# A change to a kernel

A Trainium2 kernel in raw Bass. Each change is traced through the code before it is run; then its result is given, and at the end why.

## The inputs

From the reference program:

~~~python
kernel_name = 'mk_adaln_attn_ffn_d1_seqx_r4_ac83b5'
~~~

The reference program's inputs, by name, type and shape:

~~~text
x: float32 [2, 1024, 256]
cond_8: float32 [2, 8]
L0_cond_W_base: float32 [256, 256]
L0_cond_b_base: float32 [256]
L0_cond_As: float32 [8, 16, 256]
L0_cond_Bs: float32 [8, 256, 16]
L0_attn_in_proj_w: float32 [1024, 256]
L0_attn_out_proj_w: float32 [256, 512]
L0_attn_conv_w_f: float32 [512, 4]
L0_attn_conv_b_f: float32 [512]
L0_attn_x_proj_w_f: float32 [48, 512]
L0_attn_dt_proj_w_f: float32 [512, 16]
L0_attn_dt_proj_b_f: float32 [512]
L0_attn_A_log_f: float32 [512, 16]
L0_attn_D_f: float32 [512]
L0_attn_conv_w_r: float32 [512, 4]
L0_attn_conv_b_r: float32 [512]
L0_attn_x_proj_w_r: float32 [48, 512]
L0_attn_dt_proj_w_r: float32 [512, 16]
L0_attn_dt_proj_b_r: float32 [512]
L0_attn_A_log_r: float32 [512, 16]
L0_attn_D_r: float32 [512]
L0_cond2_weight: float32 [8, 256, 256]
L0_cond2_mask: float32 [256, 256]
L0_cond2_bias: float32 [256]
L0_ffn_Wg: float32 [256, 8]
L0_ffn_bg: float32 [8]
L0_ffn_W1: float32 [8, 256, 1024]
L0_ffn_W2: float32 [8, 1024, 256]
L0_ffn_W3: float32 [8, 256, 1024]
~~~

## The kernel

This version passes the check below. Parts that the changes do not touch are left out, as marked.

~~~python
from contextlib import ExitStack
import numpy as np
import concourse.bass as bass
from concourse import mybir
F = mybir.dt.float32
I32 = mybir.dt.int32
U32 = mybir.dt.uint32
ALU = mybir.AluOpType
ACT = mybir.ActivationFunctionType
AX = mybir.AxisListType
NB, T, C = 2, 1024, 256
DI, NS, RK, KC = 512, 16, 16, 4
XD = RK + 2 * NS
E, H = 8, 1024
NTT = NB * T // 128
NT = (2 * NB * T + E * 127) // 128
PAD = KC - 1
NQ, NA = 2 * NB, 2 * NTT
TPB = T // 128
SL, TH = 64, T // 2
NU = NQ * SL
OWN = (3, 7, 10, 14, 17, 21, 24, 28, 31)
NR, ND, NH, NP, KD, LAG, EV, NW = 3, 3, 3, 3, 6, 2, 4, 3
def at(q, s):
    return q * SL + s
STEP_AT = {3: (0, 0, 1), 22: (0, 1, 0), 36: (0, 1, 1), 54: (1, 0, 0), at(1, 3): (1, 0, 1),
# ... lines 27 to 29 left out
CONV_SLOTS = {1: (24, 26, 30, 32, 38, 40, 44, 46),
              2: (at(1, 10), at(1, 12), at(1, 16), at(1, 18), at(1, 24), at(1, 26), at(1, 30), at(1, 32)),
              3: (at(1, 59), at(1, 61), at(2, 21), at(2, 23), at(2, 27), at(2, 29), at(2, 36), at(2, 38))}
CONV_AT = {9 + 2 * m_: (0, m_, 1) for m_ in range(4)}
CONV_AT |= {i: (q_, g // 2, g % 2) for q_, slots in CONV_SLOTS.items() for g, i in enumerate(slots)}
XD_AT = {19: (0, 1), 50: (1, 0), 52: (1, 1), at(1, 38): (2, 0), at(1, 40): (2, 1), at(2, 42): (3, 0), at(2, 44): (3, 1)}
AHEAD = 8
KEEP_AT = {i + AHEAD + 1: q_ for i, (q_, h_) in XD_AT.items() if h_}
X1_AT = {0: (0, 1, 0), 1: (0, 1, 1), 56: (1, 0, 0), 57: (1, 0, 1), 59: (1, 1, 0), 60: (1, 1, 1)}
IN_AT = {5 + m_: (0, m_, 1) for m_ in range(4)}
IN_AT |= {i: (1, k // 2, k % 2) for k, i in enumerate((62, 63, at(1, 1), at(1, 2), at(1, 5), at(1, 6), at(1, 8), at(1, 9)))}
GATE_AT = {at(1, 44): (0, 1, 0), at(1, 45): (0, 1, 1), at(1, 49): (0, 1, 2), at(1, 50): (0, 1, 3),
           at(2, 3): (0, 0, 0), at(2, 4): (0, 0, 1), at(2, 8): (0, 0, 2), at(2, 9): (0, 0, 3),
           at(3, 30): (1, 1, 0), at(3, 31): (1, 1, 1), at(3, 35): (1, 1, 2), at(3, 36): (1, 1, 3)}
GATES = list(GATE_AT.values())
LATE_AT = {at(2, 57): 0, at(2, 61): 1, at(3, 6): 2, at(3, 10): 3}
YG_AT = {g + 3: x for g, x in GATE_AT.items() if g + 3 < NU}
XT_AT = {at(1, 56): (0, 1), at(2, 15): (0, 0), at(3, 42): (1, 1), at(3, 55): (1, 0)}
XT_NO = {(0, 1): 2, (0, 0): 3, (1, 1): 4, (1, 0): 5}
OUT_AT = {at(1, 55): (0, 1, 0), at(1, 56): (0, 1, 1), at(2, 14): (0, 0, 0), at(2, 15): (0, 0, 1),
          at(3, 41): (1, 1, 0), at(3, 42): (1, 1, 1)}
TILE_AT = {at(2, 49): (0, 4), at(2, 53): (0, 5), at(2, 62): (0, 6), at(3, 2): (0, 7),
           at(3, 11): (0, 0), at(3, 15): (0, 1), at(3, 19): (0, 2), at(3, 23): (0, 3),
           at(3, 46): (1, 4), at(3, 50): (1, 5), at(3, 54): (1, 6), at(3, 58): (1, 7)}
TILES = list(TILE_AT.values()) + [(1, i) for i in range(4)]
TILE_NO = {x: k for k, x in enumerate(TILES)}
ROUTE = ["ed", "idx", "oh0", "oh1", "mm", "dn", "rc", "wt", "tot"] + [f"cs{e}" for e in range(E)] + [
# ... lines 57 to 59 left out
RT = {name: k + 1 for k, name in enumerate(ROUTE)}
def build(nc, d, out):
    ctx = ExitStack()
    with ctx:
        def sb(name, shape, dt=F):
            return ctx.enter_context(nc.sbuf_tensor(name, shape, dt))
        def sem(name):
            return ctx.enter_context(nc.semaphore("s_" + name))
        class Arena:
            def __init__(self, tensor):
                self.tensor, self.at = tensor, 0
            def view(self, *shape):
                n = int(np.prod(shape))
                v = self.tensor[:, self.at:self.at + n]
                self.at += n
                if len(shape) == 1:
                    return v
                names = [f"d{i}" for i in range(len(shape))]
                return v.rearrange(f"p ({' '.join(names)}) -> p {' '.join(names)}", **dict(zip(names[1:], shape[1:])))
        Y = [ctx.enter_context(nc.psum_tensor(f"ps_y{j}", [128, TH], F)) for j in range(2)]
        DU = ctx.enter_context(nc.psum_tensor("ps_du", [128, TH], F))
        U = ctx.enter_context(nc.psum_tensor("ps_u", [128, TH], F))
        DE = [ctx.enter_context(nc.psum_tensor(f"ps_de{k}", [128, TH], F)) for k in range(2)]
        P2 = [ctx.enter_context(nc.psum_tensor(f"ps{i}", [128, 512], F)) for i in range(2)]
        PS = Y + [DU, U] + DE + P2
        X_dram = nc.dram_tensor("X_scratch", (NB * T, C), F, kind="Internal").ap()
        bc_dram = nc.dram_tensor("bc_scratch", (NB * 2, 2 * NS, T), F, kind="Internal").ap()
        arena = sb("arena", [128, 42 * T + 8 * PAD])
        am = Arena(arena)
        X = [am.view(2, T) for _ in range(NB)]
        xp = am.view(4, T + 2 * PAD)
        xc = [am.view(4, T) for _ in range(2)]
        dt, ya = am.view(KD, TH), am.view(4, T)
        sc1, cdiag = am.view(2, TH), am.view(2, 4, 128)
        ring = am.view(NR, 2, 2, TH)
        dA, hh, hc = am.view(ND, TH), am.view(NH, 2, TH), am.view(NP, 2, TH)
# ... lines 96 to 108 left out
        opT = sb("opT", [128, 4, C])
        cw = sb("cw", [128, 2, 4, KC])
        cb = sb("cb", [128, 2, 4])
        xpT = sb("xpT", [128, 2, 4, XD])
        dtT = sb("dtT", [RK, 2, DI])
        dtb = sb("dtb", [128, 2, 4])
        Al = sb("Al", [128, 2, 4, NS])
        An = sb("An", [128, 2, 4, NS])
        Dd = sb("Dd", [128, 2, 4])
        wg = sb("wg", [128, 2, E])
        b2c = sb("b2c", [128, 2])
        condb = sb("condb", [128, NB, E])
        wbot = sb("wbot", [128, NB, 2, C])
        stg = sb("stg", [128, 2, 3, C])
        hlast = sb("hlast", [128, 4, NS])
        diag = sb("diag", [128, 4, 128])
        mx = sb("mx", [128, NTT, E])
        mi = sb("mi", [128, NTT, E], U32)
        warmed = sb("warmed", [128, 1])
        ones_r, bias2, bgr = rows[:, 0:128], rows[:, 128:128 + C], rows[:, 128 + C:128 + C + E]
        rv = Arena(wmT[:, :, :, :].rearrange("p b k o -> p (b k o)"))
        iot, triu, ones, lane, tile_no, ids, dump = (
            rv.view(NTT, E), rv.view(128), rv.view(128), rv.view(128), rv.view(NT), rv.view(NA), rv.view(1))
        HB = [slice(0, 512), slice(512, 1024)]
        af = Arena(arena)
        w1, w3 = af.view(NW, 2, H), af.view(NW, 2, H)
        w2 = af.view(NW, 8, C)
        xi = af.view(3, C)
        xw = af.view(2, C)
        xsT = af.view(2, 2, 128)
        sg = af.view(2, 512)
        hT = af.view(2, 8, 128)
        yo = af.view(3, C)
        oh0, oh1, mm, tot, cs, pa, pt = (af.view(NTT, E) for _ in range(7))
        idxf, wt = af.view(NTT, 2), af.view(2, NTT)
        ed, dn = af.view(NTT), af.view(NTT)
        tl, tend, tst, bse, cf = (af.view(E) for _ in range(5))
        cmpt, eif = af.view(NT, E), af.view(NT)
        posf, lof, hif = af.view(2, NTT), af.view(NA), af.view(NA)
        posi, loi, hii = (af.view(NA).bitcast(I32) for _ in range(3))
        tli = af.view(E).bitcast(I32)
        eid, tok, dest = (af.view(NT).bitcast(I32) for _ in range(3))
        hot, hit, rhs = af.view(NA, 128), af.view(NA, NT), af.view(NA, 2, NT)
        inv, tokf, desf = af.view(2, NT), af.view(NT), af.view(NT)
        l_w0, l_x0, l_ip, l_w, l_w2c, l_x, l_rc = (sem("l_" + n) for n in ("w0", "x0", "ip", "w", "w2c", "x", "rc"))
        l_late = sem("l_late")
        l_dump, l_bc = sem("l_dump"), sem("l_bc")
        l_ring = [sem(f"l_ring{k}") for k in range(NR)]
        l_st = [sem(f"l_st{k}") for k in range(2 + 4)]
        l_w13 = [sem(f"l_w13_{k}") for k in range(NW)]
        l_w2 = [sem(f"l_w2_{k}") for k in range(NW)]
        l_xi = [sem(f"l_xi{k}") for k in range(3)]
        l_add = sem("l_add")
        W0, W1, WX, WL = 4 * 16, 9 * 16, 2 * 16, 4 * 16
        full = [sem(f"full{p}") for p in range(8)]
        freed = [sem(f"freed{p}") for p in range(8)]
        dv_bss, pe_wm, dv_wm, dv_An, ac_A, gp_dz, gp_pad, gp_dw = (
            sem(n) for n in ("bss", "pwm", "wm", "An", "A", "dz", "pad", "gdw"))
        ac_cv0, dv_cv, ac_xc, ac_cd, ac_sp, ac_se, ac_ln, gp_dt = (
            sem(n) for n in ("cv0", "cv", "xc", "cd", "sp", "se", "ln", "dt"))
        ac_dA, dv_du, gp_du, dv_u, gp_u, dv_sA, dv_sB, ac_hl, gp_hc, pe_y = (
            sem(n) for n in ("dA", "du", "gdu", "u", "gu_", "sA", "sB", "hl", "hc", "y"))
        dv_hc, dv_hl = sem("dhc"), sem("dhl")
        ac_dgD, pe_D, ac_ev = (sem(n) for n in ("dgD", "D", "ev"))
        ac_z = sem("z")
        ac_X, ac_XT, pe_lg, dv_mx, dv_lg, gp_sB = (sem(n) for n in ("X", "XT", "lg", "mx", "lgt", "gsB"))
        dv_rt, ac_ex, pe_rx, gp_rw, pe_inv = (sem(n) for n in ("rt", "ex", "rx", "rw", "inv"))
        dv_xw, pe_tx, ac_xT, pe_gu, ac_sg, dv_hm, pe_yy, ac_yo = (
            sem(n) for n in ("xw", "tx", "xT", "gu", "sg", "hm", "yy", "yo"))
        def whole(t):
            return t[tuple(slice(None) for _ in t.shape)]
        def unit(i):
            q, s = divmod(i, SL)
            return q, s // 32, s // 16 % 2, s % 16
        def width_at(q, th, m):
            return (8 * q + 4 * th + m) % KD
        def own(i):
            return i % 32 in OWN
        def owned(i):
            return i // 32 * len(OWN) + sum(k <= i % 32 for k in OWN)
        def cols_of(q, th):
            return slice(th * TH, th * TH + TH) if q % 2 == 0 else slice(T - th * TH - TH, T - th * TH)
        def nth_sum(q, th, m):
            return 8 * q + 4 * th + m + 1
        def has_x(e, q, m, h):
            if q == 0 and h == 0:
                e.wait_ge(ac_xc, m + 1)
            else:
                is_read(e, ("cv", q, m, 1 - h if q % 2 else h))
        def tile_buffers(b, i):
            return i % 2, stg[:, i % 2, 0, :], stg[:, i % 2, 1, :], stg[:, i % 2, 2, :]
        place, turns, taken, early_turns = {}, [0] * 8, [0] * 8, []
        def is_full(e, name):
            p, k = place[name]
            e.wait_ge(full[p], k)
            return p
        def is_read(e, name):
            p, k = place[name]
            e.wait_ge(freed[p], k)
        blk = ctx.enter_context(nc.Block())
        @blk.tensor
        def _(e):
            def take(name, banks):
                p = min(banks, key=lambda c: taken[c])
                taken[p] = len(place) + 1
                if turns[p]:
                    e.wait_ge(freed[p], turns[p])
                turns[p] += 1
                place[name] = (p, turns[p])
                return p
            def is_free(name):
                p, k = place[name]
                e.wait_ge(freed[p], k)
            early, both_side = [2, 3, 4, 5, 6, 7], [6, 7]
            def x1(b, h, m, banks):
                if b:
                    e.wait_ge(l_x, 16)
                p = take(("x1", b, m, h), banks)
                for k in range(2):
                    t = e.matmul(PS[p][:, :], wmT[:, b, k, m * 128:m * 128 + 128], X[b][:, k, HB[h]],
                                 start=(k == 0), stop=(k == 1))
                t.then_inc(full[p], 1)
            def in_proj(b, m, h, banks):
                for mm_ in range(2):
                    is_free(("x1", b, mm_, h))
                p = take(("in", b, m, h), banks)
                for k in range(2):
                    t = e.matmul(PS[p][:, :], ipT[:, k, m * 128:m * 128 + 128], X[b][:, k, HB[h]],
                                 start=(k == 0), stop=(k == 1))
                t.then_inc(full[p], 1)
            def x_rows(q, h, banks, ks=(0, 1, 2, 3)):
                if ks[0] == 0:
                    take(("xd", q, h), banks)
                p = place["xd", q, h][0]
                for k in ks:
                    has_x(e, q, k, h)
                    t = e.matmul(PS[p][0:XD, :], xpT[:, q % 2, k, :], xc[q % 2][:, k, HB[h]], start=(k == 0),
                                 stop=(k == 3))
                if ks[-1] == 3:
                    t.then_inc(full[p], 1)
            def conv(q, m, h, ks, banks):
# ... lines 250 to 255 left out
                for k in ks:
                    f = (2 * PAD - k if q % 2 else k) + h * 512
                    t = e.matmul(PS[p][:, :], cdiag[:, m % 2, k, :], xp[:, m, f:f + 512], start=(k == 0),
                                 stop=(k == KC - 1))
                if ks[-1] == KC - 1:
                    t.then_inc(full[p], 1)
            def step_width(q, th, m, banks):
                is_free(("xd", q, th))
                p = take(("dt", q, th, m), banks)
                e.matmul(PS[p][:, :], dtT[:, q % 2, m * 128:m * 128 + 128], xd[0:RK, HB[th]], start=True,
                         stop=True).then_inc(full[p], 1)
            def second_weight(b, g):
                if (b, g) == (0, 0):
                    e.wait_ge(l_w2c, 32)
                    e.wait_ge(gp_dw, 1)
                if g == 0:
                    take(("wb", b), [b])
                p = place["wb", b][0]
                t = e.matmul(PS[p][:, :], dgw[:, b * E + g, :], ya[:, g // 2, (g % 2) * 512:(g % 2) * 512 + 512],
                             start=(g == 0), stop=(g == E - 1))
                if g == E - 1:
                    t.then_inc(full[p], 1)
            def gate(b, h, m, banks):
                p = take(("z", b, h, m), banks)
                for k in range(2):
                    t = e.matmul(PS[p][:, :], ipT[:, k, DI + m * 128:DI + m * 128 + 128], X[b][:, k, HB[h]],
                                 start=(k == 0), stop=(k == 1))
                t.then_inc(full[p], 1)
            def out_block(b, h, mo, banks, ks=(0, 1, 2, 3)):
# ... lines 285 to 287 left out
                for k in ks:
                    if (b, h) == (1, 0):
                        e.wait_ge(dv_lg, k + 1)
                    else:
                        is_free(("z", b, h, k))
                    t = e.matmul(PS[p][:, :], opT[:, k, mo * 128:mo * 128 + 128], ya[:, k, HB[h]],
# ... lines 294 to 309 left out
            def tile_T(b, i, banks):
                sX = tile_buffers(b, i)[1]
                e.wait_ge(ac_X, TILE_NO[b, i] + 1)
                p = take(("XT", b, i), banks)
                for k in range(2):
                    t = e.transpose(PS[p][:, k * 128:k * 128 + 128], sX[:, k * 128:k * 128 + 128], ident[:, :])
                t.then_inc(full[p], 1)
            def tile_lg(b, i):
                sT, p = tile_buffers(b, i)[3], place["XT", b, i][0]
                e.wait_ge(ac_XT, TILE_NO[b, i] + 1)
                for k in range(2):
                    e.matmul(PS[p][:, 0:E], sT[:, k * 128:k * 128 + 128], wg[:, k, :], start=(k == 0), stop=False)
                e.matmul(PS[p][:, 0:E], ones_r, bgr, start=False, stop=True).then_inc(pe_lg, 1)
            def add(i):
                q, th, pr, n = unit(i)
                for j in range(2):
                    m = 2 * pr + j
                    if n == 0:
                        if i >= 16:
                            qe, the, pre, _ = unit(i - 16)
                            if qe == 3 and the:
                                e.wait_ge(dv_lg, 2 * pre + j + 1)
                            else:
                                e.wait_ge(ac_ev, nth_sum(qe, the, 2 * pre + j))
                        e.wait_ge(ac_dgD, i // 16 * 2 + j + 1)
# ... lines 335 to 365 left out
            for m in range(2):
                step_width(0, 0, m, early)
            for g in range(4, E):
                second_weight(0, g)
# ... lines 370 to 376 left out
            def side_work(i):
                side = both_side
                for w in range(2):
                    if i - w in STEP_AT:
                        q, th, pr = STEP_AT[i - w]
                        step_width(q, th, 2 * pr + w, side)
                if i in CONV_AT:
                    conv(*CONV_AT[i], (0, 1), side)
# ... lines 385 to 410 left out
            def last_x2(i):
                cols = slice(i * 128, i * 128 + 128)
                p = take(("x2", 1, i), [2, 3, 6, 7])
                for k in range(2):
                    e.matmul(PS[p][:, 0:C], X[1][:, k, cols], wbot[:, 1, k, :], start=(k == 0), stop=False)
                e.matmul(PS[p][:, 0:C], ones_r, bias2, start=False, stop=True)
                for k in range(2):
                    t = e.transpose(PS[p][:, C + k * 128:C + k * 128 + 128], X[1][:, k, cols], ident[:, :])
                t.then_inc(full[p], 1)
            for i in range(NU + LAG):
                if i < NU:
                    side_work(i)
                if i >= LAG:
                    add(i - LAG)
            out_block(1, 0, 1, both_side, (0, 1))
            for k in (2, 3):
# ... lines 427 to 446 left out
            def warm(n):
                for _ in range(n):
                    e.matmul(PS[5][:, :], ident[:, :], opT[:, 0:2, :].rearrange("p k o -> p (k o)"), start=True,
                             stop=True)
# ... lines 451 to 468 left out
            def tx(i):
                e.wait_ge(dv_xw, i + 1)
                if i:
                    e.wait_ge(ac_xT, i)
                else:
                    e.wait_ge(dv_rt, RT["inv"])
                for k in range(2):
                    t = e.transpose(PS[4][:, k * 128:k * 128 + 128], xw[:, i % 2, k * 128:k * 128 + 128], ident[:, :])
                t.then_inc(pe_tx, 1)
# ... lines 478 to 491 left out
            def yy(i):
                e.wait_ge(l_w2[i % NW], 16 * (i // NW + 1))
                if i:
                    e.wait_ge(ac_yo, i)
                for k in range(8):
                    if k % 4 == 0:
                        e.wait_ge(dv_hm, 2 * i + k // 4 + 1)
                    t = e.matmul(PS[7][:, 0:C], hT[:, i % 2, k, :], w2[:, i % NW, k, :], start=(k == 0), stop=(k == 7))
                t.then_inc(pe_yy, 1)
# ... lines 501 to 510 left out
        def _(e):
            def x1(b, h):
                for m in range(2):
                    p = is_full(e, ("x1", b, m, h))
                    if m == 0:
                        is_full(e, ("x1", b, 1, h))
                    e.activation(X[b][:, m, HB[h]], PS[p][:, :], ACT.Identity, bias=bb[:, m:m + 1]).then_inc(freed[p], 1)
            def in_proj(b, m, h):
                p = is_full(e, ("in", b, m, h))
                if b:
                    for half in range(2):
                        is_full(e, ("cv", 1, m, half))
                e.activation(xp[:, m, PAD + h * 512:PAD + h * 512 + 512], PS[p][:, :], ACT.Copy).then_inc(freed[p], 1)
            def first_conv(m):
                is_read(e, ("in", 0, m, 0))
                e.activation(xc[0][:, m, HB[0]], xp[:, m, 0:TH], ACT.Identity, bias=cb[:, 0, m:m + 1],
                             scale=cw[:, 0, m, 0:1]).then_inc(ac_cv0, 1)
            def first_silu(m):
                e.wait_ge(dv_cv, 3 * (m + 1))
                e.activation(xc[0][:, m, HB[0]], xc[0][:, m, HB[0]], ACT.Silu).then_inc(ac_xc, 1)
            def conv_diag(q, m):
                if m >= 2 or q >= 1:
                    is_full(e, ("cv", q, m - 2, 1) if m >= 2 else ("cv", q - 1, m + 2, 1))
                for k in range(KC):
                    t = e.activation(cdiag[:, m % 2, k, :], ident[:, :], ACT.Copy, scale=cw[:, q % 2, m, k:k + 1])
                t.then_inc(ac_cd, 1)
            def silu(q, m, h):
                p = is_full(e, ("cv", q, m, h))
                if q >= 2:
                    e.wait_ge(pe_D, 8 * (q - 1))
                    e.wait_ge(dv_du, 4 * (q - 1))
                    e.wait_ge(gp_du, 4 * (q - 1))
                x = PS[p][:, ::-1] if q % 2 else PS[p][:, :]
                e.activation(xc[q % 2][:, m, HB[1 - h if q % 2 else h]], x, ACT.Silu,
                             bias=cb[:, q % 2, m:m + 1]).then_inc(freed[p], 1)
            def x_rows(q, h):
                p = is_full(e, ("xd", q, h))
                if q:
                    e.wait_ge(l_bc, 16 * q + 16)
                    for m in range(4):
                        is_full(e, ("dt", q - 1, 1, m))
                e.activation(xd[:, HB[h]], PS[p][0:XD, :], ACT.Copy).then_inc(freed[p], 1)
            def step_width(q, th, m):
                k = 8 * q + 4 * th + m
                if k >= KD:
                    e.wait_ge(ac_dA, 16 * ((k - KD) // 2) + 16)
                    e.wait_ge(gp_du if m % 2 else dv_du, (k - KD) // 2 + 1)
                p = is_full(e, ("dt", q, th, m))
                bias = dtb[:, q % 2, m:m + 1]
                e.activation(dt[:, width_at(q, th, m), :], PS[p][:, :], ACT.Relu, bias=bias).then_inc(ac_sp, 1)
                if k >= 2:
                    e.wait_ge(gp_dt, k - 1)
                e.activation(sc1[:, m % 2, :], PS[p][:, :], ACT.Abs, bias=bias).then_inc(freed[p], 1)
            def step_exp(q, th, pr):
                for j in range(2):
                    is_read(e, ("dt", q, th, 2 * pr + j))
                    e.activation(sc1[:, j, :], sc1[:, j, :], ACT.Exp, scale=-1.0).then_inc(ac_se, 1)
            def step_ln(q, th, pr):
                for j in range(2):
                    k = 8 * q + 4 * th + 2 * pr + j
                    e.wait_ge(ac_se, k + 1)
                    e.activation(sc1[:, j, :], sc1[:, j, :], ACT.Ln, bias=1.0).then_inc(ac_ln, 1)
            def gate(b, h, m):
                p = is_full(e, ("z", b, h, m))
                if (b, h) == (1, 0):
                    e.activation(zl[m], PS[p][:, :], ACT.Silu).then_inc(freed[p], 1)
                else:
                    e.activation(PS[p][:, :], PS[p][:, :], ACT.Silu).then_inc(ac_z, 1)
            def decay(i):
                q, th, pr, n = unit(i)
                if n == 0:
                    e.wait_ge(gp_dt, 8 * q + 4 * th + 2 * pr + 2)
                for j in (1, 0):
                    m = 2 * pr + j
                    if j and i >= 2:
                        e.wait_ge(dv_sA, i - 1)
                    if not j and i >= ND:
                        e.wait_ge(dv_sB, i - ND + 1)
                    t = e.activation(DE[i % 2][:, :] if j else dA[:, i % ND, :], dt[:, width_at(q, th, m), :], ACT.Exp,
                                     scale=An[:, q % 2, m, n:n + 1])
                t.then_inc(ac_dA, 1)
                if n == 0:
                    for j in range(2):
                        if i >= 16:
                            e.wait_ge(pe_D, i // 16 * 2 + j - 1)
                        e.activation(diag[:, 2 + j, :], ident[:, :], ACT.Copy,
                                     scale=Dd[:, q % 2, 2 * pr + j:2 * pr + j + 1]).then_inc(ac_dgD, 1)
            def keep_last(i):
                q, th, pr, n = unit(i)
                e.wait_ge(dv_sB, i + 1)
                j = 1 if own(i) else 0
                e.activation(hlast[:, 2 * pr + j:2 * pr + 2, n], hh[:, i % NH, j:2, TH - 1], ACT.Copy).then_inc(ac_hl, 1)
            def evac(i):
                q, th, pr, n = unit(i)
                e.wait_ge(pe_y, i + 1)
                if q == 0 and th == 0:
                    is_full(e, ("wb", NB - 1))
                elif q == 2:
                    for mo in range(2):
                        is_full(e, ("o", 0, 0, mo))
                for j in range(2):
                    e.activation(ya[:, 2 * pr + j, cols_of(q, th)], Y[j][:, ::-1], ACT.Copy).then_inc(ac_ev, 1)
            def tile(b, i):
                st, sX, sB, sT = tile_buffers(b, i)
                p = is_full(e, ("x2", b, i))
                if st < 2 and TILE_NO[b, i] >= 2:
                    e.wait_ge(l_st[st], 32 * (TILE_NO[b, i] // 2))
                e.activation(sX, PS[p][:, 0:C], ACT.Copy).then_inc(ac_X, 1)
            def tile_T(b, i):
                st, sX, sB, sT = tile_buffers(b, i)
                p = is_full(e, ("XT", b, i))
                if st < 2 and TILE_NO[b, i] >= 2:
                    e.wait_ge(pe_lg, TILE_NO[b, i] - 1)
                e.activation(sT, PS[p][:, 0:C], ACT.Copy).then_inc(ac_XT, 1)
            e.wait_ge(gp_pad, 1)
            e.activation(warmed[:, :], xp[:, 0, 0:1], ACT.Silu)
            e.wait_ge(l_x0, WX)
            x1(0, 0)
            e.wait_ge(l_w, W1)
# ... lines 630 to 636 left out
            for m in range(2):
                step_width(0, 0, m)
            step_exp(0, 0, 0)
            e.activation(An[:, :, :, :], Al[:, :, :, :], ACT.Exp).then_inc(ac_A, 1)
# ... lines 641 to 644 left out
            for i in range(NU):
# ... lines 646 to 650 left out
                for w in range(2):
                    if i - 2 - w in STEP_AT:
                        q, th, pr = STEP_AT[i - 2 - w]
                        step_width(q, th, 2 * pr + w)
                if i - 4 in STEP_AT:
                    step_exp(*STEP_AT[i - 4])
                if i - 5 in STEP_AT:
                    step_ln(*STEP_AT[i - 5])
                if i + 2 in CONV_AT:
                    q, m, h = CONV_AT[i + 2]
# ... lines 661 to 684 left out
            e.wait_ge(l_late, WL)
            e.activation(sTt[0], PS[p][:, :], ACT.Identity, bias=b2c[:, 0:1]).then_inc(freed[p], 1)
            e.wait_ge(dv_rt, RT["ed"])
            e.activation(ed, ed, ACT.Exp).then_inc(ac_ex, 1)
            for i in range(4):
                p = is_full(e, ("x2", 1, i))
                e.activation(xc[0][:, i, 0:2 * C], PS[p][:, :], ACT.Copy).then_inc(freed[p], 1)
            def xT(i):
                e.wait_ge(pe_tx, i + 1)
                if i >= 2:
                    e.wait_ge(pe_gu, 4 * (i - 2) + 4)
                e.activation(xsT[:, i % 2, :, :].rearrange("p k t -> p (k t)"), PS[4][:, 0:C], ACT.Copy).then_inc(ac_xT, 1)
            def silu_gu(i, c):
                e.wait_ge(pe_gu, 4 * i + 2 * c + 1)
                if i:
                    e.wait_ge(dv_hm, 2 * (i - 1) + c + 1)
                e.activation(sg[:, c, :], PS[c][:, :], ACT.Silu).then_inc(ac_sg, 1)
            def y_out(i):
                e.wait_ge(pe_yy, i + 1)
                if i >= 3:
                    e.wait_ge(l_add, 16 * (i - 2))
                e.activation(yo[:, i % 3, :], PS[7][:, 0:C], ACT.Copy).then_inc(ac_yo, 1)
            xT(0)
            for i in range(NT):
                silu_gu(i, 0)
                if i + 1 < NT:
                    xT(i + 1)
                silu_gu(i, 1)
                if i:
                    y_out(i - 1)
            y_out(NT - 1)
        @blk.vector
        def _(e):
            def first_conv(m, k):
                if k == 1:
                    e.wait_ge(ac_cv0, m + 1)
                else:
                    e.wait_ge(dv_cv, 3 * m + k - 1)
                acc = xc[0][:, m, HB[0]]
                e.scalar_tensor_tensor(acc, xp[:, m, k:k + TH], cw[:, 0, m, k:k + 1], acc, ALU.mult,
                                       ALU.add).then_inc(dv_cv, 1)
            def second_weights(b):
                p = is_full(e, ("wb", b))
                e.tensor_tensor(wbot[:, b, :, :].rearrange("p k o -> p (k o)"), X[1][:, 0, 0:512], PS[p][:, :],
                                ALU.mult).then_inc(freed[p], 1)
            def du(i):
                q, th, pr, n = unit(i)
                e.wait_ge(gp_dt, 8 * q + 4 * th + 2 * pr + 1)
                has_x(e, q, 2 * pr, th)
                if i:
                    e.wait_ge(dv_u, i)
                e.tensor_tensor(DU[:, :], dt[:, width_at(q, th, 2 * pr), :], xc[q % 2][:, 2 * pr, HB[th]],
                                ALU.mult).then_inc(dv_du, 1)
            def u(i):
                turn = i // 2
                e.wait_ge(dv_du, i // 16 + 1)
                if i:
                    e.wait_ge(dv_sB, i)
                if i and own(i - 1):
                    e.wait_ge(dv_hc, owned(i - 1))
                e.wait_ge(l_ring[turn % NR], 32 * (turn // NR + 1))
                e.tensor_tensor(U[:, :], DU[:, :], ring[:, turn % NR, 0, i % 2, :], ALU.mult).then_inc(dv_u, 1)
            def scans(i):
                q, th, pr, n = unit(i)
                e.wait_ge(ac_dA, i + 1)
                e.wait_ge(gp_u, i // 2 + 1)
                if i >= NH:
                    e.wait_ge(gp_hc, i - NH + 1)
                x = i % 32
                if th:
                    e.wait_ge(ac_hl, 32 * q + (x + 1 if x >= NH else 32 + x - NH + 1))
                elif x >= NH:
                    e.wait_ge(ac_hl, 32 * q + x - NH + 1)
                e.tensor_tensor_scan(hh[:, i % NH, 1, :], DE[i % 2][:, :], uA[:, i // 2 % 2, i % 2, :],
                                     hlast[:, 2 * pr + 1, n:n + 1] if th else 0.0, ALU.mult, ALU.add).then_inc(dv_sA, 1)
                e.wait_ge(dv_u, i + 1)
                e.tensor_tensor_scan(U[:, :] if own(i) else hh[:, i % NH, 0, :], dA[:, i % ND, :], U[:, :],
                                     hlast[:, 2 * pr, n:n + 1] if th else 0.0, ALU.mult, ALU.add).then_inc(dv_sB, 1)
            def own_product(i):
                q, th, pr, n = unit(i)
                turn = i // 2
                e.wait_ge(dv_sB, i + 1)
                if th == 0:
                    e.tensor_copy(hlast[:, 2 * pr, n:n + 1], U[:, TH - 1:TH]).then_inc(dv_hl, 1)
                if i >= NP:
                    e.wait_ge(pe_y, i - NP + 1)
                e.tensor_tensor(hc[:, i % NP, 0, :], U[:, :], ring[:, turn % NR, 1, i % 2, :], ALU.mult).then_inc(dv_hc, 1)
            def gated(b, h, m):
                p = place["z", b, h, m][0]
                e.wait_ge(ac_z, GATES.index((b, h, m)) + 1)
                e.wait_ge(ac_ev, nth_sum(2 * b + 1, 1 - h, m))
                e.tensor_tensor(ya[:, m, HB[h]], ya[:, m, HB[h]], PS[p][:, :], ALU.mult).then_inc(freed[p], 1)
            def last_gated(m):
                e.wait_ge(pe_y, at(3, 32 + 16 * (m // 2) + 16))
                is_read(e, ("z", 1, 0, m))
                e.tensor_tensor(ya[:, m, HB[0]], Y[m % 2][:, ::-1], zl[m], ALU.mult).then_inc(dv_lg, 1)
            def out_block(b, h, mo):
                p = is_full(e, ("o", b, h, mo))
                e.wait_ge(l_x, 16 * XT_NO[b, h])
                e.tensor_tensor(X[b][:, mo, HB[h]], PS[p][:, :], X[b][:, mo, HB[h]], ALU.add).then_inc(freed[p], 1)
            def tile(b, i):
                st, sX, sB, sT = tile_buffers(b, i)
                p = place["x2", b, i][0]
                e.wait_ge(ac_X, TILE_NO[b, i] + 1)
                if st < 2 and TILE_NO[b, i] >= 2:
                    e.wait_ge(l_st[st], 32 * (TILE_NO[b, i] // 2))
                e.tensor_tensor(sB, PS[p][:, C:2 * C], sX, ALU.add).then_inc(freed[p], 1)
            def tile_top(b, i):
                tt = b * TPB + i
                p = place["XT", b, i][0]
                e.wait_ge(pe_lg, TILE_NO[b, i] + 1)
                e.max(mx[:, tt, :], PS[p][:, 0:E]).then_inc(dv_mx, 1)
                e.wait_ge(dv_mx, TILE_NO[b, i] + 1)
                e.max_index(mi[:, tt, :], mx[:, tt, :], PS[p][:, 0:E]).then_inc(freed[p], 1)
# ... lines 799 to 815 left out
            for b in range(NB):
                e.wait_ge(pe_wm, b + 1)
                e.tensor_tensor(wmT[:, b, :, :], PS[b][:, :].rearrange("p (k o) -> p k o", k=2), wbT[:, :, :],
                                ALU.add).then_inc(dv_wm, 1)
            for m in range(4):
                for k in range(1, KC):
# ... lines 822 to 841 left out
            e.wait_ge(l_late, WL)
            e.tensor_scalar(sTt[1], PS[p][:, :], b2c[:, 1:2], None, ALU.add).then_inc(freed[p], 1)
            for i in range(4):
                p = is_full(e, ("lg", i))
# ... lines 846 to 848 left out
            def after(name):
                e.wait_ge(dv_rt, RT[name])
            def column(v, n):
                return v.rearrange("p (a o) -> p a o", o=1).to_broadcast([128, NA, n])
# ... lines 853 to 862 left out
            after("oh1")
            e.tensor_tensor(mm, oh0, oh1, ALU.add).then_inc(dv_rt, 1)
            e.wait_ge(ac_ex, 1)
            e.tensor_scalar(dn, ed, 1.0, None, ALU.add).then_inc(dv_rt, 1)
            after("dn")
            e.reciprocal(wt[:, 0, :], dn).then_inc(dv_rt, 1)
# ... lines 869 to 873 left out
            for k in range(E):
                e.tensor_tensor_scan(cs[:, :, k], ones[:, 0:NTT], tot[:, :, k], 0.0, ALU.mult, ALU.add).then_inc(dv_rt, 1)
            after(f"cs{E - 1}")
            e.tensor_scalar(cf, cs[:, NTT - 1, :], 127.0, None, ALU.add).then_inc(dv_rt, 1)
            after("cf")
            e.tensor_copy(tli[:, :], cf).then_inc(dv_rt, 1)
# ... lines 880 to 883 left out
            after("tl")
            e.tensor_tensor_scan(tend, ones[:, 0:E], tl, 0.0, ALU.mult, ALU.add).then_inc(dv_rt, 1)
            after("tend")
            e.tensor_tensor(tst, tend, tl, ALU.subtract).then_inc(dv_rt, 1)
# ... lines 888 to 890 left out
            after("cmp")
            e.tensor_reduce(eif, cmpt, AX.X, ALU.add).then_inc(dv_rt, 1)
            after("eif")
            e.tensor_scalar(eid[:, :], eif, -1.0, None, ALU.add).then_inc(dv_rt, 1)
            e.tensor_scalar(bse, tst, 128.0, None, ALU.mult).then_inc(dv_rt, 1)
            e.tensor_tensor(pa, cs, tot, ALU.subtract).then_inc(dv_rt, 1)
            after("pa0")
            e.wait_ge(pe_rx, 2)
            e.tensor_tensor(pa, pa, PS[0][:, 0:128].rearrange("p (a e) -> p a e", e=E), ALU.add).then_inc(dv_rt, 1)
            after("pa1")
            e.tensor_tensor(pa, pa, bse.rearrange("p (o e) -> p o e", o=1).to_broadcast([128, NTT, E]),
                            ALU.add).then_inc(dv_rt, 1)
            after("pa2")
            e.tensor_tensor(pt, oh0, pa, ALU.mult).then_inc(dv_rt, 1)
            after("pt0")
            e.tensor_reduce(posf[:, 0, :], pt, AX.X, ALU.add).then_inc(dv_rt, 1)
            after("pos0")
            e.tensor_tensor(pt, oh1, pa, ALU.mult).then_inc(dv_rt, 1)
            after("pt1")
            e.tensor_reduce(posf[:, 1, :], pt, AX.X, ALU.add).then_inc(dv_rt, 1)
            after("pos1")
            e.tensor_copy(posi[:, :], posf.rearrange("p s a -> p (s a)")).then_inc(dv_rt, 1)
            after("posi")
            e.tensor_scalar(loi[:, :], posi[:, :], 127, None, ALU.bitwise_and).then_inc(dv_rt, 1)
            e.tensor_scalar(hii[:, :], posi[:, :], 7, None, ALU.arith_shift_right).then_inc(dv_rt, 1)
            after("hi")
            e.tensor_copy(lof, loi[:, :]).then_inc(dv_rt, 1)
            e.tensor_copy(hif, hii[:, :]).then_inc(dv_rt, 1)
            after("hif")
            e.tensor_tensor(hit, tile_no.rearrange("p (o e) -> p o e", o=1).to_broadcast([128, NA, NT]),
                            column(hif, NT), ALU.is_equal).then_inc(dv_rt, 1)
            after("hit")
            e.tensor_tensor(rhs[:, :, 0, :], hit, column(ids, NT), ALU.mult).then_inc(dv_rt, 1)
            for c in range(0, NA, 8):
                e.tensor_tensor(hot[:, c:c + 8, :], lane.rearrange("p (o e) -> p o e", o=1).to_broadcast([128, 8, 128]),
                                column(lof, 128)[:, c:c + 8, :], ALU.is_equal).then_inc(dv_rt, 1)
            e.wait_ge(pe_inv, 1)
            e.tensor_copy(inv.rearrange("p w i -> p (w i)"), PS[4][:, 0:2 * NT]).then_inc(dv_rt, 1)
            after("inv")
            e.tensor_scalar(tokf, inv[:, 0, :], -1.0, None, ALU.add).then_inc(dv_rt, 1)
            e.scalar_tensor_tensor(desf, inv[:, 0, :], 0.0, dump[:, 0:1].to_broadcast([128, NT]), ALU.is_equal,
                                   ALU.mult).then_inc(dv_rt, 1)
            after("des0")
            e.tensor_tensor(desf, tokf, desf, ALU.add).then_inc(dv_rt, 1)
            e.tensor_scalar(tok[:, :], tokf, 0.0, None, ALU.max).then_inc(dv_rt, 1)
            after("des1")
            e.tensor_copy(dest[:, :], desf).then_inc(dv_rt, 1)
            def scale(i):
                e.wait_ge(l_xi[i % 3], 16 * (i // 3 + 1))
                if i >= 2:
                    e.wait_ge(pe_tx, i - 1)
                e.tensor_scalar(xw[:, i % 2, :], xi[:, i % 3, :], inv[:, 1, i:i + 1], None, ALU.mult).then_inc(dv_xw, 1)
            def hidden(i, c):
                e.wait_ge(pe_gu, 4 * i + 2 * c + 2)
                e.wait_ge(ac_sg, 2 * i + c + 1)
                if i >= 2:
                    e.wait_ge(pe_yy, i - 1)
                e.tensor_tensor(hT[:, i % 2, 4 * c:4 * c + 4, :].rearrange("p k t -> p (k t)"), PS[2 + c][:, :],
                                sg[:, c, :], ALU.mult).then_inc(dv_hm, 1)
            scale(0)
            for i in range(NT):
                if i + 1 < NT:
                    scale(i + 1)
                hidden(i, 0)
                hidden(i, 1)
        @blk.gpsimd
        def _(e):
            def step_width(q, th, m):
                k = 8 * q + 4 * th + m
                e.wait_ge(ac_sp, k + 1)
                e.wait_ge(ac_ln, k + 1)
                w = dt[:, width_at(q, th, m), :]
                e.tensor_tensor(w, w, sc1[:, m % 2, :], ALU.add).then_inc(gp_dt, 1)
            def du(turn):
                q, th, pr, n = unit(2 * turn)
                m = 2 * pr + 1
                e.wait_ge(gp_dt, 8 * q + 4 * th + m + 1)
                has_x(e, q, m, th)
                if turn:
                    e.wait_ge(gp_u, turn)
                e.tensor_tensor(duA, dt[:, width_at(q, th, m), :], xc[q % 2][:, m, HB[th]], ALU.mult).then_inc(gp_du, 1)
            def u(turn):
                if turn % 8 == 0:
                    du(turn)
                e.wait_ge(gp_du, turn // 8 + 1)
                e.wait_ge(l_ring[turn % NR], 32 * (turn // NR + 1))
                if turn >= 2:
                    e.wait_ge(dv_sA, 2 * turn - 2)
                e.tensor_tensor(uA[:, turn % 2, :, :], duA.rearrange("p (o t) -> p o t", o=1).to_broadcast([128, 2, TH]),
                                ring[:, turn % NR, 0, :, :], ALU.mult).then_inc(gp_u, 1)
            def product(i):
                turn = i // 2
                e.wait_ge(dv_sA if own(i) else dv_sB, i + 1)
                if i == 0:
                    is_full(e, ("wb", NB - 1))
                e.wait_ge(l_ring[turn % NR], 32 * (turn // NR + 1))
                if i >= NP:
                    e.wait_ge(pe_y, i - NP + 1)
                if own(i):
                    e.tensor_tensor(hc[:, i % NP, 1, :], hh[:, i % NH, 1, :], ring[:, turn % NR, 1, i % 2, :],
                                    ALU.mult).then_inc(gp_hc, 1)
                    return
                c = ring[:, turn % NR, 1, i % 2, :].rearrange("p (o t) -> p o t", o=1).to_broadcast([128, 2, TH])
                e.tensor_tensor(hc[:, i % NP, :, :], hh[:, i % NH, :, :], c, ALU.mult).then_inc(gp_hc, 1)
            e.memset(xp[:, 0, PAD:PAD + C], 0.0).then_inc(gp_dz, 1)
            e.memset(xp[:, :, 0:PAD], 0.0)
            e.memset(xp[:, :, PAD + T:], 0.0).then_inc(gp_pad, 1)
            e.wait_ge(l_w, W1)
            e.tensor_tensor(dgw, ident[:, :].rearrange("p (o f) -> p o f", o=1).to_broadcast([128, NB * E, 128]),
                            condb[:, :, :].rearrange("p b (g o) -> p (b g) o", o=1).to_broadcast([128, NB * E, 128]),
                            ALU.mult).then_inc(gp_dw, 1)
            for m in range(2):
                step_width(0, 0, m)
            u(0)
            for i in range(NU):
                if i % 2 == 0 and i + 2 < NU:
                    u(i // 2 + 1)
                if i - 6 in STEP_AT:
                    q, th, pr = STEP_AT[i - 6]
                    for j in range(2):
                        step_width(q, th, 2 * pr + j)
                product(i)
            def column(v, n):
                return v.rearrange("p (a o) -> p a o", o=1).to_broadcast([128, NA, n])
            for i in range(4):
                is_read(e, ("x2", 1, i))
                x2, xt = xc[0][:, i, 0:C], xc[0][:, i, C:2 * C]
                e.tensor_tensor(xt, xt, x2, ALU.add).then_inc(gp_sB, 1)
            e.wait_ge(dv_rt, RT["hit"])
            e.tensor_tensor(rhs[:, :, 1, :], hit, column(wt.rearrange("p s a -> p (s a)"), NT),
                            ALU.mult).then_inc(gp_rw, 1)
            e.wait_ge(dv_rt, RT["des"])
            for k in range(2 + 4):
                e.wait_ge(l_st[k], 32 * (6 if k < 2 else 1))
            def fetch(i):
                if i >= 3:
                    e.wait_ge(dv_xw, i - 2)
                e.indirect_dma_start(xi[:, i % 3, :], None, X_dram,
                                     bass.IndirectOffsetOnAxis(tok[:, i:i + 1], 0)).then_inc(l_xi[i % 3], 16)
            def add_out(i):
                e.wait_ge(ac_yo, i + 1)
                e.wait_ge(l_add, 16 * i) if i else e.wait_ge(l_dump, 16)
                e.indirect_dma_start(out, bass.IndirectOffsetOnAxis(dest[:, i:i + 1], 0), yo[:, i % 3, :], None,
                                     compute_op=ALU.add).then_inc(l_add, 16)
            for i in range(3):
                fetch(i)
            for i in range(NT):
                if i + 3 < NT:
                    fetch(i + 3)
                if i:
                    add_out(i - 1)
            add_out(NT - 1)
        @blk.sync
        def _(e):
            for dst, k in ((wrep, "wrep"), (bst, "BsT"), (asm, "As2"), (wbT, "WbT")):
                e.dma_start(whole(dst), d[k]).then_inc(l_w0, 16)
            for dst, k in ((bb, "bb"), (X[0], "xT0")):
                e.dma_start(whole(dst), d[k]).then_inc(l_x0, 16)
            e.dma_start(whole(ipT), d["ipT"]).then_inc(l_ip, 16)
            for dst, k in ((cw, "cw"), (cb, "cb"), (xpT, "xpT"), (dtT, "dtT"), (dtb, "dtb"), (Al, "Al"), (Dd, "Dd"),
                           (ident, "ident"), (condb, "condb")):
                e.dma_start(whole(dst), d[k]).then_inc(l_w, 16)
            e.wait_ge(gp_dz, 1)
            e.dma_start(out[NB * T:, :], xp[:, 0, PAD:PAD + C]).then_inc(l_dump, 16)
            e.dma_start(ya.rearrange("p a (g f) -> p (a g) f", g=2), d["w2c"]).then_inc(l_w2c, 16)
            e.dma_start(X[1][:, 0, 0:512], d["maskT"]).then_inc(l_w2c, 16)
            for dst, k in ((wg, "wg"), (rows, "rows"), (opT, "opT"), (b2c, "b2c")):
                e.dma_start(whole(dst), d[k]).then_inc(l_late, 16)
            def keep_rows(q, h):
                if q == 0:
                    is_read(e, ("xd", 0, h))
                    e.dma_start(bc_dram[0][:, HB[h]], xd[RK:XD, HB[h]]).then_inc(l_bc, 16)
                    return
                for half in range(2):
                    is_read(e, ("xd", q, half))
                e.dma_start(bc_dram[q], xd[RK:XD, :]).then_inc(l_bc, 16)
            def ring_load(turn):
                q, th, n2 = turn // 32, turn // 16 % 2, turn % 8
                e.wait_ge(l_bc, 16 * (q + 1) + (16 if q or th else 0))
                if turn >= NR:
                    e.wait_ge(gp_hc, 2 * (turn - NR) + 2)
                    if owned(2 * (turn - NR) + 1):
                        e.wait_ge(dv_hc, owned(2 * (turn - NR) + 1))
                else:
                    e.wait_ge(dv_wm, NB)
                for w in range(2):
# ... lines 1077 to 1079 left out
            def store(b, i):
                st, sX, sB, sT = tile_buffers(b, i)
                tt = b * TPB + i
                e.wait_ge(ac_X, TILE_NO[b, i] + 1)
                e.dma_start(X_dram[tt * 128:tt * 128 + 128, :], sX).then_inc(l_st[st], 16)
                is_read(e, ("x2", b, i))
                e.dma_start(out[tt * 128:tt * 128 + 128, :], sB).then_inc(l_st[st], 16)
# ... lines 1087 to 1108 left out
            def load_13(i):
                e13 = e.value_load(eid[0:1, i:i + 1], min_val=0, max_val=E - 1)
                if i >= NW:
                    e.wait_ge(pe_gu, 4 * (i - NW) + 4)
                for w, k in ((w1, "W1"), (w3, "W3")):
                    e.dma_start(w[:, i % NW, :, :], d[k][bass.ds(e13, 1)].rearrange("o p k h -> (o p) k h")).then_inc(
                        l_w13[i % NW], 16)
                if i >= NW:
                    e.wait_ge(pe_yy, i - NW + 1)
                e.dma_start(w2[:, i % NW, :, :], d["W2"][bass.ds(e13, 1)].rearrange("o p k h -> (o p) k h")).then_inc(
                    l_w2[i % NW], 16)
# ... lines 1120 to 1136 left out
def layout(i):
# ... lines 1138 to 1151 left out
    def both(k, fn):
        return ca(np.stack([fn(f[f"L0_attn_{k}_f"]), fn(f[f"L0_attn_{k}_r"])], axis=1))
# ... lines 1154 to 1170 left out
    ids = np.tile(np.arange(NB * T, dtype=np.float32).reshape(NTT, 128).T + 1, (1, 2))
# ... lines 1172 to 1178 left out
def kernel(**inputs):
# ... lines 1180 to 1184 left out
    d = {k: nc.dram_tensor("in_" + k, a.shape, mybir.dt.from_np(a.dtype), kind="ExternalInput").ap()
         for k, a in arrays.items()}
    out = nc.dram_tensor("out_x", (NB * T + 128, C), F, kind="ExternalOutput").ap()
# ... lines 1188 to 1192 left out
~~~

## The check

Each version is built for the chip and then run in the instruction-level simulator with its race detector on. The run must end, and the outputs must be finite and agree with the reference within bounds. A version can fail by a data race, a semaphore race, a deadlock, NaN or inf, wrong values, a read of memory that it has not written, or a refusal by the build. The simulator fills memory that was never written with NaN and refuses most reads of bytes that still belong to an earlier tile.

## Change 1, to the kernel above

~~~diff
--- before.py
+++ after.py
@@ -153,6 +153,7 @@
         l_w0, l_x0, l_ip, l_w, l_w2c, l_x, l_rc = (sem("l_" + n) for n in ("w0", "x0", "ip", "w", "w2c", "x", "rc"))
         l_late = sem("l_late")
         l_dump, l_bc = sem("l_dump"), sem("l_bc")
+        l_dt = sem("l_dt")
         l_ring = [sem(f"l_ring{k}") for k in range(NR)]
         l_st = [sem(f"l_st{k}") for k in range(2 + 4)]
         l_w13 = [sem(f"l_w13_{k}") for k in range(NW)]
@@ -182,6 +183,11 @@
             return q, s // 32, s // 16 % 2, s % 16
         def width_at(q, th, m):
             return (8 * q + 4 * th + m) % KD
+        def width_is_whole(e, k):
+            if k < 2:
+                e.wait_ge(gp_dt, k + 1)
+            else:
+                e.wait_ge(l_dt, 16 * (k // 2))
         def own(i):
             return i % 32 in OWN
         def owned(i):
@@ -559,7 +565,7 @@
                 bias = dtb[:, q % 2, m:m + 1]
                 e.activation(dt[:, width_at(q, th, m), :], PS[p][:, :], ACT.Relu, bias=bias).then_inc(ac_sp, 1)
                 if k >= 2:
-                    e.wait_ge(gp_dt, k - 1)
+                    width_is_whole(e, k - 2)
                 e.activation(sc1[:, m % 2, :], PS[p][:, :], ACT.Abs, bias=bias).then_inc(freed[p], 1)
             def step_exp(q, th, pr):
                 for j in range(2):
@@ -579,7 +585,8 @@
             def decay(i):
                 q, th, pr, n = unit(i)
                 if n == 0:
-                    e.wait_ge(gp_dt, 8 * q + 4 * th + 2 * pr + 2)
+                    for j in range(2):
+                        width_is_whole(e, 8 * q + 4 * th + 2 * pr + j)
                 for j in (1, 0):
                     m = 2 * pr + j
                     if j and i >= 2:
@@ -729,7 +736,7 @@
                                 ALU.mult).then_inc(freed[p], 1)
             def du(i):
                 q, th, pr, n = unit(i)
-                e.wait_ge(gp_dt, 8 * q + 4 * th + 2 * pr + 1)
+                width_is_whole(e, 8 * q + 4 * th + 2 * pr)
                 has_x(e, q, 2 * pr, th)
                 if i:
                     e.wait_ge(dv_u, i)
@@ -955,16 +962,14 @@
                 hidden(i, 1)
         @blk.gpsimd
         def _(e):
-            def step_width(q, th, m):
-                k = 8 * q + 4 * th + m
-                e.wait_ge(ac_sp, k + 1)
-                e.wait_ge(ac_ln, k + 1)
-                w = dt[:, width_at(q, th, m), :]
-                e.tensor_tensor(w, w, sc1[:, m % 2, :], ALU.add).then_inc(gp_dt, 1)
+            def first_width(m):
+                e.wait_ge(ac_sp, m + 1)
+                e.wait_ge(ac_ln, m + 1)
+                e.tensor_tensor(dt[:, m, :], dt[:, m, :], sc1[:, m, :], ALU.add).then_inc(gp_dt, 1)
             def du(turn):
                 q, th, pr, n = unit(2 * turn)
                 m = 2 * pr + 1
-                e.wait_ge(gp_dt, 8 * q + 4 * th + m + 1)
+                width_is_whole(e, 8 * q + 4 * th + m)
                 has_x(e, q, m, th)
                 if turn:
                     e.wait_ge(gp_u, turn)
@@ -999,16 +1004,19 @@
             e.tensor_tensor(dgw, ident[:, :].rearrange("p (o f) -> p o f", o=1).to_broadcast([128, NB * E, 128]),
                             condb[:, :, :].rearrange("p b (g o) -> p (b g) o", o=1).to_broadcast([128, NB * E, 128]),
                             ALU.mult).then_inc(gp_dw, 1)
+            def step_widths(q, th, pr):
+                k = 8 * q + 4 * th + 2 * pr
+                e.wait_ge(ac_sp, k + 2)
+                e.wait_ge(ac_ln, k + 2)
+                e.dma_start(dt[:, k % KD:k % KD + 2, :], sc1[:, :, :], accum_op=ALU.add).then_inc(l_dt, 16)
             for m in range(2):
-                step_width(0, 0, m)
+                first_width(m)
             u(0)
             for i in range(NU):
                 if i % 2 == 0 and i + 2 < NU:
                     u(i // 2 + 1)
-                if i - 6 in STEP_AT:
-                    q, th, pr = STEP_AT[i - 6]
-                    for j in range(2):
-                        step_width(q, th, 2 * pr + j)
+                if i - 5 in STEP_AT:
+                    step_widths(*STEP_AT[i - 5])
                 product(i)
             def column(v, n):
                 return v.rearrange("p (a o) -> p a o", o=1).to_broadcast([128, NA, n])
~~~

### Trace

1. Hunks in order.
 - New semaphore `l_dt`.
 - New helper `width_is_whole(e, k)`: `gp_dt >= k+1` for k below 2, else `l_dt >= 16*(k//2)`.
 - ACT `step_width`: the wait before the Abs into `sc1[:, m % 2]`.
 - ACT `decay`: the wait at n == 0 on two `dt` slots.
 - DVE `du`: the wait on one `dt` slot.
 - GpSimd `step_width` becomes `first_width`, for slots 0 and 1 only. GpSimd `du` gets the new wait.
 - New `step_widths`: a DMA adding `sc1` (2 x 512) into `dt[:, k % KD:k % KD + 2]`.
 - Main loop: issue moves from `i - 6` to `i - 5`.

2. Counts. A pair has k = 8q + 4th + 2pr, always even, and p = k/2 runs 0..15. Pair 0 is done by `first_width(0)` and `first_width(1)`, so `gp_dt` ends at 2. Pairs 1..15 are one DMA each, so after pair p `l_dt` is 16p. The helper asks 16*(k//2): k=2 and k=3 ask 16, k=4 and 5 ask 32, k=30 and 31 ask 240. Each matches. For k=0 and 1, `gp_dt` 1 and 2 match.

3. Slots. KD = 6, so k % 6 is 0, 2 or 4, and the slice 0:2, 2:4 or 4:6 stays within `am.view(KD, TH)`. `width_at` gives the same numbers for k and k+1. In `sc1`, row j belongs to m = 2pr + j, so m % 2 = j; source row 0 meets slot k and row 1 meets slot k+1. Shapes are [128, 2, 512] on both sides, fp32, and no destination element is named twice.

4. Is an accumulating DMA from this engine legal? The Trainium skill's DMA page ties per-element accumulate to GpSimd issue, and SBUF to SBUF copies are within a DMA's reach. There is no cast, and dim 0 alone carries partitions. Each partition has a contiguous 1024 fp32 run on both sides, below the 2048-element figure for the compute unit. The kernel's own indirect call spells its keyword `compute_op=`, while this one uses `accum_op=`. Whether the plain builder takes that name cannot be read from the code; it stays a small build risk.

5. Are the DMA's inputs finished at issue? `e.wait_ge(ac_sp, k + 2)` covers both Relu writes into `dt`, and `e.wait_ge(ac_ln, k + 2)` covers both Ln writes into `sc1`. Each increment hangs on its producing activation, one per k in order. For k=2 they are 4 and 4, exactly pair 1's totals.

6. Can two of these DMAs be in flight on `l_dt`? The skill warns that a shared semaphore can be met by partial counts of two DMAs. Pair 2's DMA needs `ac_ln >= 6`. That Ln follows the Abs for k=4, preceded by `width_is_whole(e, 2)`, `l_dt >= 16`. So pair 1 has fully landed before pair 2 can issue. At the end, k=30's Abs asks for `l_dt >= 224`, pair 14's total. At most one is ever in flight, so no mixed count.

7. Does a later Abs overwrite `sc1` under the DMA's read? The same wait guards it: Abs for k waits for the pair of k-2, read included. k=2 and k=3 wait `gp_dt` 1 and 2, after `first_width` has read rows 0 and 1. The Exp and Ln in place follow the Abs through `freed` and `ac_se`.

8. Slot reuse. Relu of k=6 writes slot 0. It waits `ac_dA >= 16`, so all decays of units 0..15 are done, and `dv_du >= 1`. k=7 waits `ac_dA >= 16` and `gp_du >= 1`. The DMA for pair 3 writes slots 0 and 1 only after `ac_sp >= 8`, so it inherits both. For k=8 in slot 2, held by k=2: `ac_dA >= 32`, and the decays behind it waited `l_dt >= 16` at unit 16. So the old accumulate had landed before the new Relu.

9. Do all readers wait for the whole width?
 - `decay(16)` has pair 1 and waits k=2 and k=3: 16.
 - DVE `du` at unit 16 waits k=2: 16.
 - GpSimd `du(8)` waits k=3: 16, needed because a DMA is not ordered with later work of its issuer.
 - ACT decays after n == 0 follow on the same queue.
No printed reader of `dt` keeps an old `gp_dt` count above 2. Hidden lines could hold one; none is assumed.

10. Moving the issue to `i - 5`: can GpSimd block itself? For STEP_AT[3], ACT runs `step_ln` at its iteration 8, and GpSimd now waits for it at iteration 8, before `product(8)`. Products 0..7 are issued and `u(5)` (units 10 and 11) precedes the wait. ACT's `decay(8)` needs `dv_sA >= 7` (scan 6) and `dv_sB >= 6`. Scan 6 asks `gp_hc >= 4` and `gp_u >= 4`, already met. A `keep_last` of unit 7 would need scan 7, asking `gp_hc >= 5`, also met. PE's widths at iterations 3 and 4 precede `add(1)` and `add(2)`. Lines of ACT's loop before this point are left out; the printed dependencies form no cycle.

11. Does the issue come before the need on GpSimd's own queue? `u` for unit i+2 is called at i. Pair 1: issued at 8, needed at 14. Pair 2: 27 against 30. Pair 3: 41 against 46. Pair 4: 59 against 62. Pair 5: at(1,3) is 67, so 72 against 78. Later entries are left out but move one iteration earlier than before, which helps this side.

12. Removed waits. The old `step_width` waited `ac_sp` and `ac_ln` at k+1; both survive as k+2 in one go. Its same-engine add ordered later GpSimd reads by `gp_dt`, now replaced in `du`. `first_width(m)` addresses `dt[:, m]` and `sc1[:, m]`, the same slots as before for k=0 and 1.

13. End of run: the arena is later reused by weights. The last DMA is waited for at the n == 0 decay of unit 240, ahead of every later scan and product, so reuse gated on those stays covered. Values: Relu plus ln(1 + exp(-|x|)) is added once per slot in fp32, unchanged in meaning.

14. Weighing: no fault emerges. The riskiest new access is the in-flight accumulate on `dt` and `sc1`. It is closed by `width_is_whole(e, k - 2)` before the next Abs and by the readers' waits. What remains is the builder's acceptance of the keyword and unseen loop lines. The forecast is a pass.

Verdict before the run: it passes the check (chance of passing: 84 in 100).

### Result

The version passed the check. It also gave the right result on a Trainium2 chip.

## Why change 1 passed

A near version failed with a semaphore race:

~~~text
SemaphoreRace: Activation (I-4246) waits for semaphore $160 s_dt >= 2, which can be met by Pool (I-10713) (incremented it to 16) and also by Pool (I-10716) (incremented it to 32): on hardware the wait may pass after either.
~~~

From that version to this one (the hunks that bear on the fault; 2 others are left out):

~~~diff
--- before.py
+++ after.py
@@ -183,4 +184,9 @@
         def width_at(q, th, m):
             return (8 * q + 4 * th + m) % KD
+        def width_is_whole(e, k):
+            if k < 2:
+                e.wait_ge(gp_dt, k + 1)
+            else:
+                e.wait_ge(l_dt, 16 * (k // 2))
         def own(i):
             return i % 32 in OWN
@@ -560,5 +566,5 @@
                 e.activation(dt[:, width_at(q, th, m), :], PS[p][:, :], ACT.Relu, bias=bias).then_inc(ac_sp, 1)
                 if k >= 2:
-                    e.wait_ge(gp_dt, k - 1)
+                    width_is_whole(e, k - 2)
                 e.activation(sc1[:, m % 2, :], PS[p][:, :], ACT.Abs, bias=bias).then_inc(freed[p], 1)
             def step_exp(q, th, pr):
@@ -580,5 +586,6 @@
                 q, th, pr, n = unit(i)
                 if n == 0:
-                    e.wait_ge(gp_dt, 8 * q + 4 * th + 2 * pr + 2)
+                    for j in range(2):
+                        width_is_whole(e, 8 * q + 4 * th + 2 * pr + j)
                 for j in (1, 0):
                     m = 2 * pr + j
@@ -956,14 +963,12 @@
         @blk.gpsimd
         def _(e):
-            def step_width(q, th, m):
-                k = 8 * q + 4 * th + m
-                e.wait_ge(ac_sp, k + 1)
-                e.wait_ge(ac_ln, k + 1)
-                w = dt[:, width_at(q, th, m), :]
-                e.dma_start(w, sc1[:, m % 2, :], accum_op=ALU.add).then_inc(gp_dt, 16)
+            def first_width(m):
+                e.wait_ge(ac_sp, m + 1)
+                e.wait_ge(ac_ln, m + 1)
+                e.tensor_tensor(dt[:, m, :], dt[:, m, :], sc1[:, m, :], ALU.add).then_inc(gp_dt, 1)
             def du(turn):
                 q, th, pr, n = unit(2 * turn)
                 m = 2 * pr + 1
-                e.wait_ge(gp_dt, 8 * q + 4 * th + m + 1)
+                width_is_whole(e, 8 * q + 4 * th + m)
                 has_x(e, q, m, th)
                 if turn:
@@ -1000,14 +1005,17 @@
                             condb[:, :, :].rearrange("p b (g o) -> p (b g) o", o=1).to_broadcast([128, NB * E, 128]),
                             ALU.mult).then_inc(gp_dw, 1)
+            def step_widths(q, th, pr):
+                k = 8 * q + 4 * th + 2 * pr
+                e.wait_ge(ac_sp, k + 2)
+                e.wait_ge(ac_ln, k + 2)
+                e.dma_start(dt[:, k % KD:k % KD + 2, :], sc1[:, :, :], accum_op=ALU.add).then_inc(l_dt, 16)
             for m in range(2):
-                step_width(0, 0, m)
+                first_width(m)
             u(0)
             for i in range(NU):
                 if i % 2 == 0 and i + 2 < NU:
                     u(i // 2 + 1)
-                if i - 6 in STEP_AT:
-                    q, th, pr = STEP_AT[i - 6]
-                    for j in range(2):
-                        step_width(q, th, 2 * pr + j)
+                if i - 5 in STEP_AT:
+                    step_widths(*STEP_AT[i - 5])
                 product(i)
             def column(v, n):
~~~

It could most easily have broken at the completion count of the accumulating DMA. In the near version each width was its own `e.dma_start(w, sc1[:, m % 2, :], accum_op=ALU.add).then_inc(gp_dt, 16)`, while waiters still counted widths by ones. The message shows Activation waiting for `s_dt >= 2`, which I-10713 (to 16) or I-10716 (to 32) can meet. The waiter is likely the Abs for k = 3 (`k - 1`) or `decay(0)`; both ask 2.

Here pair 0 stays a compute add, one `gp_dt` each, ending at 2. Each later pair is one DMA, and `e.wait_ge(l_dt, 16 * (k // 2))` asks its full total: 16 for pair 1, 240 for pair 15.

Totals alone would not do with two DMAs in flight. `width_is_whole(e, k - 2)` before the Abs prevents that: k = 4 waits for 16, and pair 2's DMA needs `ac_ln >= 6`, which follows that Abs. The same wait keeps `sc1` unchanged while the DMA reads it.

The deciding rule is in the Trainium skill's DMA page: only the full 16 means landed, and while two DMAs in flight raise one semaphore, a wait for less than their sum does not tell which has landed. The message reports the second half: a wait for 2 that either of two DMAs can meet.

The trace in hindsight. The forecast was right. Step 6 decided it: pair 2 needs `ac_ln >= 6`, behind an Abs that waits for `l_dt >= 16`, so one DMA is in flight; k = 30 asks 224, which is 16 x 14. Steps 2, 7 and 8 close the counts, the `sc1` overwrite and slot reuse, and recount correctly. Step 4's doubt about `accum_op=` is settled: the near version used it and got as far as the race message, and this one ran on the chip. Step 10 rested partly on left-out lines of the ACT loop, and step 11 on left-out `STEP_AT` entries; the finished run settles both for this schedule.

To carry over. When a compute add becomes a DMA, recount every wait on its semaphore as full multiples of 16, and for each wait find what makes the DMAs it counts land before the next on that semaphore can issue.
